# Two-batch network: tree-routed expert projections, full attention, and blockwise head attention

A Trainium2 kernel in Tile, and a series of changes to it. Each change is traced through the code, then its result is given.

Each batch of 2048 tokens is normalised and routed through three decision trees. GPSIMD indirect DMAs scatter its rows into 31 tiles of 128 slots in `XS[0]` or `XS[1]`, `mlp` runs each tile through its leaf's weights into `YS`, and `ungather` fetches the results as keys, values and queries. `ffn_s` and `ffn_o` compute softmax attention block by block; `head_load` to `head_out` run the second attention head by head, with exponentials from `head_exp` feeding `head_pv`. `Plan` sorts traced steps by (time, index) and interleaves them with the main loops, while `manual()` names PE, Activation and DVE as hand-scheduled engines. Data dependencies and slots (22 for `k4`, two for the PSUM tag `M`) are tracked automatically; manual dependencies make each `xs` load wait for all sixteen scatters, and `issue_after` edges order the GPSIMD queue.

## The inputs

The reference program's inputs, by name, type and shape:

~~~text
L0_attn_x: float32 [2, 2048, 256]
L0_attn_Wq: float32 [256, 256]
L0_attn_bq: float32 [256]
L0_attn_Wk: float32 [256, 256]
L0_attn_bk: float32 [256]
L0_attn_Wv: float32 [256, 256]
L0_attn_bv: float32 [256]
L0_attn_Wo: float32 [256, 256]
L0_attn_bo: float32 [256]
L0_attn_rel_bias: float32 [32, 16]
L0_attn_W1: float32 [256, 256]
L0_attn_b1: float32 [256]
L0_attn_W2: float32 [256, 256]
L0_attn_b2: float32 [256]
L0_ffn_q_node_w: float32 [15, 256]
L0_ffn_q_node_b: float32 [15]
L0_ffn_q_w1: float32 [16, 256, 64]
L0_ffn_q_b1: float32 [16, 64]
L0_ffn_q_w2: float32 [16, 64, 256]
L0_ffn_q_b2: float32 [16, 256]
L0_ffn_k_node_w: float32 [15, 256]
L0_ffn_k_node_b: float32 [15]
L0_ffn_k_w1: float32 [16, 256, 64]
L0_ffn_k_b1: float32 [16, 64]
L0_ffn_k_w2: float32 [16, 64, 256]
L0_ffn_k_b2: float32 [16, 256]
L0_ffn_v_node_w: float32 [15, 256]
L0_ffn_v_node_b: float32 [15]
L0_ffn_v_w1: float32 [16, 256, 64]
L0_ffn_v_b1: float32 [16, 64]
L0_ffn_v_w2: float32 [16, 64, 256]
L0_ffn_v_b2: float32 [16, 256]
~~~

## The kernel

This version passes the check below. Parts that the changes do not touch are left out, as marked.

~~~python
from contextlib import ExitStack
import numpy as np
import concourse.bass as bass
from concourse import mybir
F32 = mybir.dt.float32
F32R = mybir.dt.float32r
BF = mybir.dt.bfloat16
U32 = mybir.dt.uint32
AF = mybir.ActivationFunctionType
ALU = mybir.AluOpType
AX = mybir.AxisListType
DRAM = bass.MemoryType.DRAM
PSUM = bass.MemoryType.PSUM
P = 128
S = 2048
D = 256
NB = 16
NF = 3
NL = 16
NN = 15
NT = 31
NOV = NT - NL
SL = NT * P
W1C = 132
WC = W1C + D
WB = 4
VA = 17
FK, FV, FQ = 0, 1, 2
LEAD = 3
ORDER = ((FK, FV, FQ), (FK, FQ, FV))
class Net:
    def __init__(self, tc, ctx, I, out):
        self.tc, self.nc, self.I, self.out = tc, tc.nc, I, out
        pool = lambda n, b, **k: ctx.enter_context(tc.tile_pool(name=n, bufs=b, **k))
        self.const = pool("const", 1)
        self.sb = pool("sb", 2)
        self.ps = pool("ps", 2, space=PSUM)
        self.dr = pool("dr", 1, space=DRAM)
        self.st = [dict() for _ in range(2)]
        dd = lambda n, s, dt=F32: self.dr.tile(s, dt, name=n)
        self.X1 = [dd(f"x1{b}", [S, D]) for b in range(2)]
        self.X2 = [dd(f"x2{b}", [S, D]) for b in range(2)]
        self.H = [dd(f"hh{b}", [S, D]) for b in range(2)]
        self.QD = [dd(f"qd{b}", [2, D, S]) for b in range(2)]
        self.KD = [dd(f"kd{b}", [2, D, S]) for b in range(2)]
        self.VD = [dd(f"vd{b}", [S, NB * VA]) for b in range(2)]
        self.NBD = [dd(f"nbd{b}", [S, D]) for b in range(2)]
    def at(self, t):
        self.tc.cur_priority = int(t)
    def k4(self, name):
        return self.sb.tile([P, 1024], F32, name=name, tag="k4", bufs=22)
    def psT(self, name="psT", tag="A"):
        if tag == "M":
            return self.psM(name)[:, :512]
        return self.ps.tile([P, 512], F32, name=name, tag="A", bufs=4)
    def psM(self, name="psM"):
        return self.ps.tile([P, 1024], F32, name=name, tag="M", bufs=2)
    def row(self, name, shape=(P, D)):
        return self.sb.tile(list(shape), F32, name=name, tag="row", bufs=10)
    def setup(self):
        nc, I, c = self.nc, self.I, self.const
        def load(name, shape, src, eng=None):
            t = c.tile(shape, F32, name=name)
            (eng or nc.sync).dma_start(t, src)
            return t
        self.ident = load("ident", [P, P], I["ident"])
        self.nwT = load("nwT", [P, 2, NF * NN], I["node_wT"].rearrange("(c p) n -> p c n", p=P))
        nb = load("nb", [P, NF * NN], I["node_b"].broadcast_to((P, NF * NN)))
        self.nnb = c.tile([P, NF * NN], F32, name="nnb")
        nc.vector.tensor_scalar(self.nnb, nb, -1.0, None, ALU.mult)
        self.iot = load("iot", [P, 64], I["iot"])
        tri32 = load("tri32", [P, P], I["tri"])
        self.tri = c.tile([P, P], BF, name="trib")
        nc.vector.tensor_copy(self.tri, tri32)
        self.onesb = c.tile([P, P], BF, name="onesb")
        nc.vector.memset(self.onesb, 1.0)
        self.iovf = load("iovf", [P, NOV * NL], I["iovf"])
        self.wbase = load("wbase", [P, NF * NOV], I["wbase"])
        self.il128 = load("il128", [P, NF * NL], I["il128"])
        self.mhalf = c.tile([P, 16], F32, name="mhalf")
        nc.vector.memset(self.mhalf, -0.5)
        self.hid = []
        for k in range(4):
            h = c.tile([P, P], F32, name=f"hid{k}")
            nc.vector.memset(h[64:P, :], 0.0)
            nc.vector.memset(h[64:65, :], 1.0)
            self.hid.append(h)
        self.hidn = 0
        self.wb = []
        for k in range(WB):
            w = c.tile([P, 2, WC], F32, name=f"wb{k}")
            nc.gpsimd.memset(w[64:P, :, W1C:], 0.0)
            self.wb.append(w)
        self.wn = 0
        self.XS = [self.dr.tile([SL, D], F32, name=f"xs{k}") for k in range(2)]
        self.YS = [[self.dr.tile([SL, D], F32, name=f"ys{b}{f}") for f in range(NF)] for b in range(2)]
        self.qka = [None] * 3
        self.gates = []
    def zero_slots(self, k):
        nc = self.nc
        if k == 0:
            self.zero = self.row("zero")
            nc.gpsimd.memset(self.zero, 0.0)
        x = self.XS[k].rearrange("(a p) d -> p a d", p=P)
        for a in range(0, NT, 8):
            m = min(8, NT - a)
            nc.sync.dma_start(x[:, a : a + m], self.zero[:, None, :].broadcast_to((P, m, D)))
    def late_setup(self):
        nc, I, c = self.nc, self.I, self.const
        def load(name, shape, src):
            t = c.tile(shape, F32, name=name)
            nc.sync.dma_start(t, src)
            return t
        ch = "(c p) n -> p c n"
        self.WqT = load("WqT", [P, 2, D], I["WqT"].rearrange(ch, p=P))
# ... lines 116 to 124 left out
        ones = c.tile([P, 16], F32, name="ones")
        nc.vector.memset(ones, 1.0)
        zeros = c.tile([P, 16], F32, name="zeros")
        nc.vector.memset(zeros, 0.0)
        self.zrow = self.dr.tile([1, S], F32, name="zrow")
        nc.sync.dma_start(self.zrow.rearrange("o (p a) -> (o p) a", p=P), zeros)
        self.one = self.dr.tile([1, S], F32, name="oned")
        nc.sync.dma_start(self.one.rearrange("o (p a) -> (o p) a", p=P), ones)
        self.w12 = self.sb.tile([P, 4, D], F32, name="w12", tag="h4", bufs=1)
        w1, w2 = self.w12[:, 0:2], self.w12[:, 2:4]
        self.b1 = b1 = self.sb.tile([P, 2], F32, name="b1", tag="b1", bufs=1)
# ... lines 136 to 139 left out
        self.W12 = c.tile([P, 2, D], F32, name="W12")
        for m in range(2):
            ps = self.psT("psw", "bg")
            for k in range(2):
                nc.tensor.matmul(ps[:, :D], w1[:, k, m * P : (m + 1) * P], w2[:, k, :], start=k == 0, stop=k == 1)
            nc.vector.tensor_copy(self.W12[:, m, :], ps[:, :D])
            yield
        ps = self.psT("psw", "bg")
        for k in range(2):
            nc.tensor.matmul(ps[:, :D], b1[:, k : k + 1].broadcast_to((P, P)), w2[:, k, :], start=k == 0, stop=k == 1)
        nc.vector.tensor_tensor(self.b12, ps[:, :D], self.b12, ALU.add)
        yield
    def pool(self, m):
        if self.gates:
            self.gates[1] = m.ins
    def stats(self, x, mv):
        st = self.sb.tile([P, 6], F32, name="bnst", tag="bnst", bufs=3)
        self.nc.vector.bn_stats(st, x)
        self.nc.vector.bn_aggr(mv, st)
    def rstd(self, mv, n, eps):
        r = self.sb.tile([P, n], F32, name="rstd", tag=f"rstd{n}", bufs=5)
        v = self.sb.tile([P, n], F32, name="veps", tag=f"veps{n}", bufs=5)
        self.nc.vector.tensor_scalar(v, mv, eps, None, ALU.add)
        self.pool(self.nc.gpsimd.tensor_tensor(r, v, self.mhalf[:, :n], ALU.pow))
        return r
    def route_load(self, b, g, src):
        st = self.st[b]
        xt = self.k4("xn").rearrange("p (i d) -> p i d", i=4)
        st.setdefault("xn", [None] * 4)[g] = xt
        self.nc.sync.dma_start(xt, src[g * 512 : (g + 1) * 512].rearrange("(i p) d -> p i d", p=P))
    def layer_norm(self, x, mv, r):
        for i in range(4):
            (self.nc.gpsimd if i == 3 else self.nc.vector).tensor_scalar(
                x[:, i], x[:, i], mv[:, i, 0:1], r[:, i : i + 1], ALU.subtract, ALU.mult
            )
            if i < 2:
                yield
    def route_group(self, b, g, tag="bg"):
        nc = self.nc
        st = self.st[b]
        if g == 0:
            st["bits"] = self.sb.tile([P, NB, NF * NN], BF, name="bits", tag="bits", bufs=1)
        xt = st["xn"][g]
        mv = self.sb.tile([P, 4, 2], F32, name="mv", tag="mv4", bufs=5)
        for i in range(4):
            self.stats(xt[:, i], mv[:, i])
            if i < 3:
                yield
        r = self.rstd(mv[:, :, 1], 4, 1e-5)
        yield
        yield from self.layer_norm(xt, mv, r)
        xT = self.k4("xT").rearrange("p (c t) -> p c t", c=2)
        for c in range(2):
            yield
            pt = self.psT("ptr", tag)
            for i in range(4):
                nc.tensor.transpose(pt[:, i * P : (i + 1) * P], xt[:, i, c * P : (c + 1) * P], self.ident)
            nc.scalar.copy(xT[:, c, :], pt)
        yield
        sc = self.psT("psc", "bg")
        for i in range(4):
            for c in range(2):
                nc.tensor.matmul(
                    sc[:, i * 64 : i * 64 + NF * NN], xT[:, c, i * P : (i + 1) * P], self.nwT[:, c, :],
                    start=c == 0, stop=c == 1,
                )
        nc.vector.tensor_tensor(
            st["bits"][:, 4 * g : 4 * g + 4, :],
            sc[:, :256].rearrange("p (i n) -> p i n", i=4)[:, :, : NF * NN],
            self.nnb[:, None, :].broadcast_to((P, 4, NF * NN)),
            ALU.is_ge,
        )
    def route_sort(self, b, f0=0, f1=NF):
# ... lines 213 to 215 left out
        G = NB * n
        bits = st["bits"].rearrange("p i (f n) -> p i f n", f=NF)[:, :, f0:f1]
        def shape(t, s):
            k = "abc"[: len(s) - 1]
            pat = "p (%s) -> p %s" % (" ".join(k), " ".join(k))
            return t[:, : int(np.prod(s[1:]))].rearrange(pat, **dict(zip(k, s[1:])))
        def T(name, s, dt=F32, bufs=1):
            m = int(np.prod(s[1:])) * NF // n
            return shape(self.sb.tile([P, m], dt, name=name, tag=name, bufs=bufs), s)
        def R(n, s):
            return shape(self.k4(n), s)
# ... lines 227 to 242 left out
        W = n * NL
# ... lines 244 to 303 left out
        for f in range(f0, f1):
            st["pos", f] = pos[:, :, f - f0 : f - f0 + 1]
        for f in range(f0, f1):
            st["ph", f] = st.get(("ph", f), 0) + 1
        yield
        le = R("le", [P, n * NOV, NL])
# ... lines 310 to 318 left out
        wix = T("wix", [P, n * NOV], U32, 4)
        v.tensor_tensor(wix, lf, self.wbase[:, f0 * NOV : f1 * NOV], ALU.add)
        for f in range(f0, f1):
            st["wix", f] = wix[:, (f - f0) * NOV : (f - f0 + 1) * NOV]
    def xs(self, b, f):
        return self.XS[(NF * b + ORDER[b].index(f)) % 2]
    def scatter(self, b, f, i):
        tc, st = self.tc, self.st[b]
        ws = st.setdefault(("ws", f, st["ph", f]), [])
        with ExitStack() as after:
            for g in self.gates + [m.ins for m in ws[:1]]:
                after.enter_context(tc.issue_after(g))
            m = self.nc.gpsimd.indirect_dma_start(
                out=self.xs(b, f), out_offset=bass.IndirectOffsetOnAxis(ap=st["pos", f][:, i], axis=0),
                in_=st["xn"][i // 4][:, i % 4], in_offset=None,
            )
        key = f"xs{f}_{b}_{st['ph', f]}"
        tc.declare_no_dep(m.ins, group=key, reason="the rows are distinct slots")
        tc.add_to_no_dep_group(key, m.ins)
        ws.append(m)
    def mlp(self, b, f, u, tags=("bg", "bg", "bg")):
        nc, st = self.nc, self.st[b]
        ts = [t for t in (2 * u, 2 * u + 1) if t < NT]
        n = len(ts)
        xs = self.sb.tile([P, 2, D], F32, name="xs", tag="xs", bufs=3)
        ld = nc.sync.dma_start(
            xs[:, :n], self.xs(b, f)[2 * u * P : (2 * u + n) * P].rearrange("(t p) d -> p t d", p=P)
        )
        for m in st["ws", f, st["ph", f]]:
            info = mybir.DependencyInfo(mybir.DependencyClass.Sync, mybir.DependencyReason.DATA)
            self.tc.add_manual_dep(ld.ins, m.ins.name, info, reason="rows of every scatter")
        w = self.wb[self.wn % WB]
        w2 = w[:, :, W1C:]
        self.wn += 1
        wt = self.I["wt"]
        if 2 * u < NL:
            l0 = f * NL + 2 * u
            nc.sync.dma_start(w[:, :, :W1C], wt[l0 : l0 + 2, :, :W1C].rearrange("t p d -> p t d"))
            self.wdma = nc.sync.dma_start(w2[0:65], wt[l0 : l0 + 2, :65, W1C:].rearrange("t p d -> p t d"))
        else:
            for k, t in enumerate(ts):
                c = t - NL
                with self.tc.issue_after(self.wdma.ins):
                    l = nc.sync.value_load(st["wix", f][0:1, c : c + 1], min_val=f * NL, max_val=f * NL + NL - 1)
                self.wdma = nc.sync.dma_start(w[:, k], wt[bass.ds(l, 1)].rearrange("t p d -> p (t d)"))
        yield
        pt = self.psT("pxt", tags[0])
        for k in range(n):
            for c in range(2):
                nc.tensor.transpose(pt[:, (2 * k + c) * P : (2 * k + c + 1) * P], xs[:, k, c * P : (c + 1) * P], self.ident)
        xT = self.sb.tile([P, 512], F32, name="mxT", tag="mxT", bufs=2)
        nc.scalar.copy(xT[:, : n * 256], pt[:, : n * 256])
        yield
        p1 = self.psT("p1", tags[1])
        for c in range(2):
            for k in range(n):
                nc.tensor.matmul(
                    p1[64 * k : 64 * k + 64, :P], w[:, k, c * 64 : c * 64 + 64], xT[:, (2 * k + c) * P : (2 * k + c + 1) * P],
                    start=c == 0, stop=c == 1,
                )
        hs = []
        for k in range(n):
            h = self.hid[self.hidn % 4]
            self.hidn += 1
            q = slice(64 * k, 64 * k + 64)
            nc.scalar.activation(h[0:64, :], p1[q, :P], AF.Relu, bias=w[q, k, P : P + 1])
            hs.append(h)
        yield
        p2 = self.psT("p2", tags[2])
        for k in range(n):
            nc.tensor.matmul(p2[:, k * D : (k + 1) * D], hs[k], w2[:, k, :], start=True, stop=True)
        y = self.sb.tile([P, 2, D], F32, name="y", tag="ys", bufs=2)
        nc.scalar.copy(y[:, :n].rearrange("p t d -> p (t d)"), p2[:, : n * D])
        nc.sync.dma_start(
            self.YS[b][f][2 * u * P : (2 * u + n) * P].rearrange("(t p) d -> p t d", p=P), y[:, :n]
        )
    def ungather(self, b, f, i, t):
        with ExitStack() as after:
            for g in self.gates:
                after.enter_context(self.tc.issue_after(g))
            self.gathered = self.nc.gpsimd.indirect_dma_start(
                out=t, out_offset=None, in_=self.YS[b][f],
                in_offset=bass.IndirectOffsetOnAxis(ap=self.st[b]["pos", f][:, i], axis=0),
            )
    def ffn_kst(self, b, i):
        st = self.st[b]
        if i % 4 == 0:
            st["kst", i // 4] = self.k4("kst").rearrange("p (i d) -> p i d", i=4)
        self.ungather(b, FK, i, st["kst", i // 4][:, i % 4])
    def ffn_k(self, b, i0):
        nc, st = self.nc, self.st[b]
        j = i0 // 4
        if i0 % 4 == 0:
            for n in ("kh", "kl"):
                st[n, j] = self.k4(n).bitcast(F32R).rearrange("p (c k) -> p c k", c=2)
        pt = self.psT("pkt")
        p4 = pt.rearrange("p (c i t) -> p c i t", c=2, i=2)
        for k in range(2):
            for c in range(2):
                nc.tensor.transpose(p4[:, c, k], st["kst", j][:, i0 % 4 + k, c * P : (c + 1) * P], self.ident)
        ks = slice(i0 % 4 * P, (i0 % 4 + 2) * P)
        p3 = pt.rearrange("p (c k) -> p c k", c=2)
# ... lines 421 to 423 left out
    def ffn_vst(self, b, i):
        st = self.st[b]
        if i % 4 == 0:
            st["vst", i // 4] = self.k4("vst").rearrange("p (i d) -> p i d", i=4)
        self.ungather(b, FV, i, st["vst", i // 4][:, i % 4])
# ... lines 429 to 444 left out
    def ffn_s(self, b, i):
# ... lines 446 to 450 left out
        for c in range(2):
            nc.tensor.transpose(pt[:, c * P : (c + 1) * P], qr[:, c * P : (c + 1) * P], self.ident)
        qh = self.sb.tile([P, 2, P], F32R, name="qh", tag="qh", bufs=2)
        ql = self.sb.tile([P, 2, P], F32R, name="ql", tag="ql", bufs=2)
# ... lines 455 to 458 left out
        m2 = self.sb.tile([P, 2], F32, name="m2", tag="m2", bufs=2)
        sh = []
        for h in range(2):
            yield
            ps = self.psM("s")
            for n, (q, c, r) in enumerate(terms):
                if n == 3:
                    yield
                for k in range(2):
                    nc.tensor.matmul(
                        ps[:, k * 512 : k * 512 + 512], q[:, c, :], st[r, 2 * h + k][:, c, :],
                        start=n == 0, stop=n == len(terms) - 1,
                    )
            nc.vector.tensor_reduce(m2[:, h : h + 1], ps, AX.X, ALU.max)
            sh.append(ps)
        nm = self.sb.tile([P, 1], F32, name="nm", tag="nm", bufs=2)
        nc.vector.tensor_reduce(nm, m2, AX.X, ALU.max)
        nc.vector.tensor_scalar(nm, nm, -1.0 / 16, None, ALU.mult)
        yield
        z2 = self.sb.tile([P, 2], F32, name="z2", tag="z2", bufs=3)
        pr = []
        for h in range(2):
            p = self.sb.tile([P, 1024], F32, name="pr", tag="P", bufs=6)
            nc.scalar.activation(p, sh[h], AF.Exp, bias=nm, scale=1.0 / 16, accum_out=z2[:, h : h + 1])
            pr.append(p)
            st["pr", i] = pr, z2
            yield
    def ffn_o(self, b, i, src, dst):
        nc, st = self.nc, self.st[b]
        pr, z2 = st.pop(("pr", i))
        xr = self.row("xr")
        nc.sync.dma_start(xr, src[i * P : (i + 1) * P])
        acc = None
        def tr(g):
            tp = self.psT("ppt", "A")
            for k in range(4):
                kb = 4 * g + k
                nc.tensor.transpose(tp[:, k * P : (k + 1) * P], pr[kb // 8][:, kb % 8 * P : (kb % 8 + 1) * P], self.ident)
            ph = self.sb.tile([P, 512], F32R, name="ph", tag="ph", bufs=3)
            pl = self.sb.tile([P, 512], F32R, name="pl", tag="pl", bufs=3)
            nc.scalar.copy(ph, tp)
            nc.vector.tensor_tensor(pl, tp, ph.bitcast(F32), ALU.subtract)
            return ph, pl
        def mm(g, ph, pl):
            for k in range(4):
                kb = 4 * g + k
                for n, (p, r) in enumerate(((ph, "vh"), (ph, "vl"), (pl, "vh"))):
                    nc.tensor.matmul(
                        acc[:, :D], p[:, k * P : (k + 1) * P], st[r, g][:, k, :],
                        start=kb == 0 and n == 0, stop=kb == 15 and n == 2,
                    )
# ... lines 510 to 523 left out
        z = self.sb.tile([P, 1], F32, name="z", tag="z", bufs=2)
# ... lines 525 to 530 left out
    def mid_prep(self, b, g):
        nc = self.nc
        h = self.sb.tile([P, 4, D], F32, name="h", tag="h4", bufs=1)
        nc.sync.dma_start(h, self.X1[b][g * 512 : (g + 1) * 512].rearrange("(i p) d -> p i d", p=P))
        yield
        mv = self.sb.tile([P, 4, 2], F32, name="mv", tag="mv4", bufs=5)
        for i in range(4):
            self.stats(h[:, i], mv[:, i])
            if i < 3:
                yield
        r = self.rstd(mv[:, :, 1], 4, 1e-5)
        yield
        yield from self.layer_norm(h, mv, r)
        hT = self.k4("hT").rearrange("p (c t) -> p c t", c=2)
        for c in range(2):
            yield
            pt = self.psT("pht", "bg")
            for i in range(4):
                nc.tensor.transpose(pt[:, i * P : (i + 1) * P], h[:, i, c * P : (c + 1) * P], self.ident)
            nc.scalar.copy(hT[:, c, :], pt)
        yield
        for i in range(4):
            nc.gpsimd.tensor_tensor(h[:, i], h[:, i], self.bo, ALU.add)
        nc.sync.dma_start(self.H[b][g * 512 : (g + 1) * 512].rearrange("(i p) d -> p i d", p=P), h)
        for w, (wt, dst) in enumerate(((self.WqT, self.QD), (self.WkT, self.KD))):
            for m in range(2):
                ps = self.psT("pqk", "bg")
                for c in range(2):
                    nc.tensor.matmul(ps, wt[:, c, m * P : (m + 1) * P], hT[:, c, :], start=c == 0, stop=c == 1)
                hi = self.sb.tile([P, 512], F32R, name="qhi", tag="xs", bufs=3)
                lo = self.sb.tile([P, 512], F32R, name="qlo", tag="ys", bufs=2)
                bias = self.bqk[:, w, m : m + 1]
                nc.scalar.activation(hi, ps, AF.Identity, bias=bias)
                nc.vector.scalar_tensor_tensor(lo, ps, bias, hi.bitcast(F32), ALU.add, ALU.subtract)
                rows = slice(m * P, (m + 1) * P)
                nc.sync.dma_start(dst[b][0, rows, g * 512 : (g + 1) * 512], hi.bitcast(F32))
                nc.sync.dma_start(dst[b][1, rows, g * 512 : (g + 1) * 512], lo.bitcast(F32))
                yield
        for i in range(4):
            ps = self.psT("pv", "bg")
            for c in range(2):
                nc.tensor.matmul(ps[:, :D], hT[:, c, i * P : (i + 1) * P], self.WvT[:, c, :], start=c == 0, stop=c == 1)
            va = self.sb.tile([P, NB, VA], F32, name="va", tag="va", bufs=2)
            nc.gpsimd.memset(va[:, :, 16:17], 1.0)
            nc.vector.tensor_tensor(
                va[:, :, 0:16], ps[:, :D].rearrange("p (c d) -> p c d", d=16),
                self.bv.rearrange("p (c d) -> p c d", d=16), ALU.add,
            )
            t = (4 * g + i) * P
            nc.sync.dma_start(self.VD[b][t : t + P], va.rearrange("p c e -> p (c e)"))
            yield
    def head_load(self, b, h, parts=2):
        nc, st = self.nc, self.st[b]
        v = self.sb.tile([P, NB * VA + 16], F32, name="vv", tag="vv", bufs=3)
        nc.vector.memset(v[:, NB * VA :], 0.0)
        nc.sync.dma_start(v[:, : NB * VA], self.VD[b][h * P : (h + 1) * P])
        st["vv", h] = v
        sl = (b * NB + h) % 3
        if b == 0 and h < 3:
            ts = []
            for k in range(4):
                t = self.k4("qka")
                nc.gpsimd.memset(t, 0.0)
                if k >= 2:
                    nc.sync.dma_start(t[48:49], self.one[:, :1024])
                ts.append(t.bitcast(F32R))
            self.qka[h] = ts
        qka = self.qka[sl]
        tok = slice(h * P, (h + 1) * P)
        for w, src in ((0, self.QD[b]), (1, self.KD[b])):
            for e in range(2):
                t = qka[2 * w + e].bitcast(F32).rearrange("r (c t) -> r c t", c=8)
                for r, hl in ((0, 0), (16, 1 - w), (32, w)):
                    nc.sync.dma_start(
                        t[r : r + 16], src[hl, e * P : (e + 1) * P, tok].rearrange("(c d) t -> d c t", d=16)
                    )
        for e in range(2):
            nc.sync.dma_start(qka[e][48:49].bitcast(F32), self.zrow[:, :1024])
        st["q", h] = qka
        st["mx", h] = self.sb.tile([P, NB, 4], F32, name="mx", tag="mx", bufs=3)[:, :, :parts]
# ... lines 611 to 624 left out
    def head_shift(self, b, h):
        nc, st = self.nc, self.st[b]
        qka = st["q", h]
        m = self.sb.tile([P, NB], F32, name="m16", tag="m16", bufs=2)
# ... lines 629 to 632 left out
        mr = self.sb.tile([NB, P], F32R, name="mr", tag="mr", bufs=2)
# ... lines 634 to 638 left out
    def head_exp(self, b, h, kb, wide=False):
        nc, st = self.nc, self.st[b]
        qka = st["q", h]
        st["pt", h, kb] = []
        for k in range(2):
            pt = self.sb.tile([P, 1024], F32, name="pt", tag="P", bufs=6)
            st["pt", h, kb].append(pt)
            pw = self.psM("pst") if wide else None
            for j in range(2):
                js = slice(j * 512, j * 512 + 512)
                ps = pw[:, js] if wide else self.psT("pst")
                nc.tensor.matmul(
                    ps, qka[2 + kb // 8][:, kb % 8 * P : (kb % 8 + 1) * P], qka[k][:, js], start=True, stop=True
                )
                if not wide:
                    nc.scalar.activation(pt[:, js], ps, AF.Exp)
                elif j == 1:
                    nc.scalar.activation(pt, pw, AF.Exp)
                yield
    def head_pv(self, b, h, kb):
        nc, st = self.nc, self.st[b]
        if kb == 0:
            st["pacc", h] = self.psT("pacc", "A")
        acc = st["pacc", h]
        pt = st.pop(("pt", h, kb))
        for j in range(4):
            nc.tensor.matmul(
                acc[32 * j : 32 * j + 32, :], st["vv", h][:, kb * VA : kb * VA + 32],
                pt[j // 2][:, j % 2 * 512 : j % 2 * 512 + 512],
                start=kb == 0, stop=kb == NB - 1, tile_position=(0, 32 * j),
            )
    def head_bias(self, b, h):
        nc, st = self.nc, self.st[b]
        tb = self.sb.tile([P, 3, P], F32, name="tb", tag="tb", bufs=2)
        nc.sync.dma_start(tb, self.I["toep"][h])
        vn = self.row("vn", (P, NB, 16))
        nc.sync.dma_start(
            vn, self.VD[b].rearrange("t (c e) -> (t c) e", e=VA)[h * S : (h + 1) * S, 0:16].rearrange("(j p) d -> p j d", p=P)
        )
        yield
        vf = vn.rearrange("p j d -> p (j d)")
        ps = self.psT("pnb", "bg")
        nc.tensor.matmul(ps[:, :256], tb[:, 1], vf, start=True, stop=False)
        nc.tensor.matmul(ps[:, 16:256], tb[:, 0], vf[:, 0:240], start=False, stop=False)
        nc.tensor.matmul(ps[:, 0:240], tb[:, 2], vf[:, 16:256], start=False, stop=True)
        nb = self.row("nbt", (P, NB, 16))
        nc.scalar.copy(nb.rearrange("p j d -> p (j d)"), ps[:, :256])
        nc.sync.dma_start(
            self.NBD[b].rearrange("t (c d) -> (t c) d", d=16)[h * S : (h + 1) * S].rearrange("(j p) d -> p j d", p=P), nb
        )
        yield
        sv = self.sb.tile([P, 2, 16], F32, name="sv", tag="sv", bufs=2)
        v3 = st["vv", h][:, : NB * VA].rearrange("p (c e) -> p e c", e=VA)[:, 0:16, :]
        nc.vector.tensor_reduce(sv[:, 0], v3, AX.X, ALU.add)
        nc.vector.tensor_scalar(sv[:, 1], sv[:, 0], self.rb[:, 1, h : h + 1], None, ALU.mult)
        nc.vector.tensor_scalar(sv[:, 0], sv[:, 0], self.rb[:, 0, h : h + 1], None, ALU.mult)
        yield
        pf = self.psT("pf", "bg")
        for k in range(2):
            nc.tensor.matmul(pf[:, :16], self.far[:, k], sv[:, k], start=k == 0, stop=k == 1)
        fs = self.sb.tile([P, 16], F32, name="fs", tag="fs", bufs=2)
        nc.vector.tensor_copy(fs, pf[:, :16])
        st["fs", h] = fs
    def head_out(self, b, h):
# ... lines 703 to 705 left out
        ac = self.sb.tile([P, 512], F32, name="ac", tag="mxT", bufs=2)
# ... lines 707 to 722 left out
        rz = self.sb.tile([P, 4, 4, 1], F32, name="rz", tag="rz", bufs=2)
# ... lines 724 to 730 left out
        for x, y, wt, nm in ((a, hb, self.WoT, "pwo"), (hb, nb, self.W12, "pw12")):
# ... lines 732 to 744 left out
            mv = self.sb.tile([P, 2], F32, name="mv1", tag="mv1", bufs=2)
            self.stats(a, mv)
            r = self.sb.tile([P, 1], F32, name="r1", tag="r1", bufs=2)
# ... lines 748 to 752 left out
class Plan:
    def __init__(self):
        self.steps, self.n = [], 0
    def add(self, t, f):
        self.steps.append((t, len(self.steps), f))
        self.n = -1
    def spread(self, fs, t0, t1):
        for k, f in enumerate(fs):
            self.add(t0 + (t1 - t0) * k / len(fs), f)
    def gen(self, g, ts):
        for t in ts:
            self.add(t, lambda: next(g, None))
    def run(self, pos):
        if self.n < 0:
            self.steps.sort(key=lambda p: p[:2])
            self.n = 0
        while self.n < len(self.steps) and self.steps[self.n][0] <= pos:
            self.steps[self.n][2]()
            self.n += 1
    def flush(self):
        self.run(float("inf"))
def line(t0, t1, n):
    return [t0 + (t1 - t0) * k / n for k in range(n)]
def build(tc, I, out):
    with ExitStack() as ctx:
        n = Net(tc, ctx, I, out)
        xin = [I["x"][b * S : (b + 1) * S] for b in range(2)]
        xout = [out[b * S : (b + 1) * S] for b in range(2)]
        manual = lambda: tc.manual_schedule(engines={mybir.EngineType.PE, mybir.EngineType.Activation, mybir.EngineType.DVE})
        def scatters(b, f):
            return [lambda i=i: n.scatter(b, f, i) for i in range(NB)]
        def route(p, b, g, t, d=1):
            p.gen(n.route_group(b, g), [t + d * x for x in (0, 0.07, 0.14, 0.21, 0.4, 0.47, 0.54, 0.75, 0.82, 0.95)])
        def prep(p, b, g, t, d=1):
            ts = (0, 0.25, 0.3, 0.35, 0.4, 0.62, 0.67, 0.72, 0.9, 0.96, 1.03, 1.1, 1.2, 1.3, 1.4, 1.48, 1.56, 1.64, 1.7)
            p.gen(n.mid_prep(b, g), [t + d * x for x in ts])
        def sort(p, b, t0, t1):
            p.gen(n.route_sort(b), line(t0, t1, 24))
        def mlps(p, b, spans):
            for f, (t0, t1) in zip(ORDER[b], spans):
                d = (t1 - t0) / 16
                for u in range(16):
                    t = t0 + u * d
                    p.gen(n.mlp(b, f, u), [t - 3 * d, t - 1.33 * d, t - 0.67 * d, t])
        def stage(blocks, plan, hooks):
            N = len(blocks)
            o = [n.ffn_o(b, i, src, dst) for b, i, src, dst in blocks]
            s = [n.ffn_s(b, i) for b, i, _, _ in blocks]
            pos = [0.0]
            def go(k, part, g, cost):
                next(g, None)
                pos[0] += cost
                for f in hooks.get((k, part), ()):
                    f()
                plan.run(pos[0])
            none = iter(())
            S = lambda k: s[k] if k < N else none
            def start():
                for k in range(5):
                    next(s[k])
                for k in range(2):
                    next(s[k])
                yield
                for k in range(2):
                    for p in range(6):
                        next(s[k])
                        yield
                    next(s[2 + k])
                    yield
                next(o[0])
                yield
            def loop():
                for k in range(N):
                    pos[0] = float(k)
                    go(k, "S0a", S(k + 2), 0.105)
                    go(k, "tr1", o[k], 0.035)
                    go(k, "mm0", o[k], 0.105)
                    go(k, "S0b", S(k + 2), 0.105)
                    if k > 0:
                        go(k, "q", S(k + 3), 0.02)
                    go(k, "tr2", o[k], 0.035)
                    go(k, "S1a", S(k + 2), 0.105)
                    go(k, "tr3", o[k], 0.035)
                    go(k, "S1b", S(k + 2), 0.105)
                    go(k, "mm1", o[k], 0.105)
                    go(k, "mm2", o[k], 0.105)
                    go(k, "exp0", S(k + 2), 0)
                    go(k, "tr0", o[k + 1] if k + 1 < N else none, 0.035)
                    go(k, "exp1", S(k + 2), 0)
                    go(k, "g", S(k + 5), 0)
                    go(k, "mm3", o[k], 0.1)
            return start, loop
        def values(b, j):
            return [lambda i=i: n.ffn_v(b, i) for i in range(4 * j, 4 * j + 4)]
        def keys(b):
            return [lambda i=i: n.ffn_k(b, i) for i in range(0, NB, 2)]
        def change(p):
            k, v = keys(1), [values(1, j) for j in range(4)]
            p.spread([lambda i=i: n.ffn_kst(1, i) for i in range(NB)], 9.5, 13)
            p.spread([lambda i=i: n.ffn_vst(1, i) for i in range(8)], 13.6, 14.4)
            p.spread([lambda i=i: n.ffn_vst(1, i) for i in range(8, NB)], 14.6, 15.4)
            return {
                (13, "mm3"): k[0:4], (14, "S0a"): k[4:6], (14, "tr1"): k[6:8],
                (15, "S1b"): v[0], (15, "mm3"): v[1], (16, "S0a"): v[2], (16, "mm0"): v[3],
            }
        plan = Plan()
        put = plan.add
        def sroute(b, t0, t1, t2):
            for g in range(4):
                gg = n.route_group(b, g, "A")
                put(t0 + (t1 - t0) * g / 4, lambda gg=gg: list(gg))
            if b:
                put(t2, lambda: list(n.route_sort(b)))
                return
            k, qv = n.route_sort(b, 0, 1), n.route_sort(b, 1, NF)
            for j, g in enumerate((k, qv)):
                put(t2 + j, lambda g=g: [next(g, None) for _ in range(22)])
                put(t2 + 2, lambda g=g: list(g))
        def xload(b, src, gs=range(4)):
            for g in gs:
                n.route_load(b, g, src)
        blocks = lambda src, dst: [(b, i, src[b], dst[b]) for b in range(2) for i in range(NB)]
        pa = Plan()
        ha = change(pa)
        start, loop = stage(blocks(xin, n.X1), pa, ha)
        put(0, lambda: xload(0, xin[0]))
        put(1, n.setup)
        sroute(0, 2, 12, 12)
        plan.spread([lambda k=k: n.zero_slots(k) for k in range(2)], 4, 5)
        for f, t in zip(ORDER[0], (30, 50, 98)):
            plan.spread(scatters(0, f), t, t + 16)
        for j, f in enumerate(ORDER[0]):
            dt = 45 / 16
            for u in range(16):
                g = n.mlp(0, f, u, ("M", "A", "A"))
                t = 52 + 45 * j + u * dt
                plan.gen(g, [max(52 + 45 * j, t - 2 * dt)] + [t + k * dt / 3 for k in range(3)])
        put(80, lambda: xload(1, xin[1]))
        sroute(1, 84, 100, 104)
        plan.spread([lambda i=i: n.ffn_kst(0, i) for i in range(NB)], 100, 110)
        plan.spread(keys(0), 120, 130)
        plan.spread([lambda i=i: n.ffn_vst(0, i) for i in range(NB)], 144, 160)
        for j in range(4):
            plan.spread(values(0, j), 164 + 2 * j, 166 + 2 * j)
        plan.gen(start(), line(190, 200, 20))
        plan.flush()
        with manual():
            n.gates = [n.gathered.ins, n.gathered.ins]
            for f, t in zip(ORDER[1], (0, 1.3, 5.5)):
                pa.spread(scatters(1, f), t, t + 1.3)
            pa.gen(n.late_setup(), (0.2, 1, 1.2, 1.4))
            mlps(pa, 1, ((2.5, 5.5), (5.5, 8.5), (8.5, 12)))
            for g in range(4):
                prep(pa, 0, g, 16.2 + 1.4 * g)
# ... lines 907 to 909 left out
            NH = len(seq)
            bias = [n.head_bias(b, h) for b, h in seq]
            shift = [n.head_shift(b, h) for b, h in seq]
            outs = [n.head_out(b, h) for b, h in seq]
            maxs = [iter([lambda s=s, u=u: n.head_max(*seq[s], u) for u in range(32)]) for s in range(NH)]
            pa.add(18.2, lambda: n.head_load(0, 0, 4))
            pa.gen(bias[0], (18.3, 20, 20.4, 20.6))
            pa.spread([lambda u=u: n.head_max(0, 0, u) for u in range(64)], 19, 30)
            pa.gen(shift[0], (30.5, 30.8))
            pa.add(30.3, lambda: n.head_load(0, 1))
            pa.spread([lambda: next(maxs[1])()] * (2 * LEAD), 30.8, 32)
            loop()
            pa.flush()
            pb, pc = Plan(), Plan()
            hc = change(pc)
            start, loop = stage(blocks(n.X2, xout), pc, hc)
            start = start()
            prep(pb, 1, 3, 0.2, 0.6)
            for g in range(4):
                pb.add(4 * g + 4.9, lambda g=g: n.route_load(0, g, n.X2[0]))
                route(pb, 0, g, 4 * g + 5.2, 0.6)
            sort(pb, 0, 18, 20)
            for f, t in zip(ORDER[0], (20, 21.1, 24.4)):
                pb.spread(scatters(0, f), t, t + 1)
            mlps(pb, 0, ((21.7, 24.5), (24.5, 27.5), (27.5, 30.6)))
            pb.spread([lambda i=i: n.ffn_kst(0, i) for i in range(NB)], 25, 27)
            pb.spread([lambda i=i: n.ffn_vst(0, i) for i in range(8)], 28, 29)
            for g, t in enumerate((26, 27.5, 29.2)):
                pb.add(t, lambda g=g: n.route_load(1, g, n.X2[1]))
                route(pb, 1, g, t + 0.3, 0.4)
            pb.spread(keys(0), 31.1, 31.6)
            pb.spread([lambda i=i: n.ffn_vst(0, i) for i in range(8, NB)], 31.6, 31.9)
            pb.gen(start, (31.5, 31.7, 31.76, 31.82, 31.88))
            nout = {0: 1, 2: 1, 3: 1, 5: 1, 6: 1, 8: 1, 9: 1, 10: 1, 12: 1}
            pv = None
            for s, (b, h) in enumerate(seq):
                def do_max():
                    if s + 1 < NH:
                        f = next(maxs[s + 1], None) or (s + 2 < NH and next(maxs[s + 2], None))
                        if f:
                            f()
                for kb in range(NB):
                    e = n.head_exp(b, h, kb, s == NH - 1 and kb < 12)
                    next(e, None)
                    do_max()
                    pb.run(s + kb / NB)
                    next(e, None)
                    next(e, None)
                    do_max()
                    next(e, None)
                    next(e, None)
                    if pv:
                        n.head_pv(*pv)
                    pv = (b, h, kb)
                    if s > 0 and kb in nout:
                        next(outs[s - 1], None)
                    if s + 1 < NH:
                        if kb in (15 - LEAD, 16 - LEAD):
                            next(shift[s + 1], None)
                        if kb in (4, 8, 11, 13):
                            next(bias[s + 1], None)
                    if kb == 1 and s + 2 < NH:
                        n.head_load(*seq[s + 2])
            pb.flush()
            for _ in range(2):
                next(start)
            n.head_pv(*pv)
            v = sum((values(0, j) for j in range(4)), [])
            for k, _ in enumerate(start):
                for f in v[2 * k : 2 * k + 2]:
                    f()
            for f in v[2 * k + 2 :]:
                f()
            pc.gen(outs[-1], line(0, 1, 9))
            pc.add(1.3, lambda: n.route_load(1, 3, n.X2[1]))
            route(pc, 1, 3, 1.6, 1)
            sort(pc, 1, 2.8, 5)
            for f, t in zip(ORDER[1], (5, 6.3, 8.6)):
                pc.spread(scatters(1, f), t, t + 1.2)
            mlps(pc, 1, ((7, 9.2), (9.2, 11.4), (11.4, 13.4)))
            loop()
            pc.flush()
_BT = (8, 12, 16, 23, 32, 46, 64, 91)
def _bucket(n):
    m = abs(n)
    r = m if m < 8 else 7 + sum(m >= t for t in _BT)
    return min(r, 15) + (16 if n < 0 else 0)
def host(inputs):
    a = {k: np.ascontiguousarray(v) for k, v in inputs.items()}
    A = lambda n: a["L0_attn_" + n]
# ... lines 1000 to 1002 left out
    I = {}
    I["x"] = A("x").reshape(2 * S, D)
    I["node_wT"] = np.concatenate([Fn(p, "node_w") for p in order], 0).T
    I["node_b"] = np.concatenate([Fn(p, "node_b") for p in order], 0)[None]
    wt = np.zeros((NF, NL, P, WC), f32)
    for f, p in enumerate(order):
        w1, b1, w2, b2 = (Fn(p, n) for n in ("w1", "b1", "w2", "b2"))
# ... lines 1010 to 1038 left out
    I["iovf"] = np.tile(np.repeat(np.arange(NOV), NL).astype(f32), (P, 1))
    I["wbase"] = np.tile(NL * np.repeat(np.arange(NF), NOV), (P, 1)).astype(f32)
    I["il128"] = np.tile(128.0 * np.arange(NL), (P, NF)).astype(f32)
    return {k: np.ascontiguousarray(v) for k, v in I.items()}
def kernel(**inputs):
# ... lines 1044 to 1048 left out
    I = {n: nc.dram_tensor(n, v.shape, mybir.dt.from_np(v.dtype), kind="ExternalInput").ap() for n, v in arrays.items()}
    out = nc.dram_tensor("out", (2 * S, D), F32, kind="ExternalOutput").ap()
# ... lines 1051 to 1055 left out
~~~

## The check

Each version is built for the chip and then run in the instruction-level simulator with its race detector on. The run must end, and the outputs must be finite and agree with the reference within bounds. A version can fail by a data race (a PSUM bank conflict among them), a semaphore race, a deadlock, NaN or inf, wrong values, a read of memory that it has not written, or a refusal by the build. The simulator fills memory that was never written with NaN and refuses most reads of bytes that still belong to an earlier tile. Tile gives a tile its slot at its first write; tiles of one tag take their slots in the order in which the code first writes them, while other ready work may be reordered; a deadlock over slots is found when the kernel is built.

## Change 1, to the kernel above

~~~diff
--- before.py
+++ after.py
@@ -784,7 +784,7 @@
         def route(p, b, g, t, d=1):
             p.gen(n.route_group(b, g), [t + d * x for x in (0, 0.07, 0.14, 0.21, 0.4, 0.47, 0.54, 0.75, 0.82, 0.95)])
         def prep(p, b, g, t, d=1):
-            ts = (0, 0.25, 0.3, 0.35, 0.4, 0.62, 0.67, 0.72, 0.9, 0.96, 1.03, 1.1, 1.2, 1.3, 1.4, 1.48, 1.56, 1.64, 1.7)
+            ts = (0, 0.25, 0.3, 0.35, 0.4, 0.55, 0.6, 0.65, 0.85, 0.92, 1, 1.1, 1.2, 1.3, 1.4, 1.48, 1.56, 1.64, 1.7)
             p.gen(n.mid_prep(b, g), [t + d * x for x in ts])
         def sort(p, b, t0, t1):
             p.gen(n.route_sort(b), line(t0, t1, 24))
@@ -928,10 +928,10 @@
             for g in range(4):
                 pb.add(4 * g + 4.9, lambda g=g: n.route_load(0, g, n.X2[0]))
                 route(pb, 0, g, 4 * g + 5.2, 0.6)
-            sort(pb, 0, 18, 20)
-            for f, t in zip(ORDER[0], (20, 21.1, 24.4)):
+            sort(pb, 0, 18, 19.6)
+            for f, t in zip(ORDER[0], (19.7, 20.8, 24.1)):
                 pb.spread(scatters(0, f), t, t + 1)
-            mlps(pb, 0, ((21.7, 24.5), (24.5, 27.5), (27.5, 30.6)))
+            mlps(pb, 0, ((21.4, 24.2), (24.2, 27.2), (27.2, 30.4)))
             pb.spread([lambda i=i: n.ffn_kst(0, i) for i in range(NB)], 25, 27)
             pb.spread([lambda i=i: n.ffn_vst(0, i) for i in range(8)], 28, 29)
             for g, t in enumerate((26, 27.5, 29.2)):
@@ -939,7 +939,7 @@
                 route(pb, 1, g, t + 0.3, 0.4)
             pb.spread(keys(0), 31.1, 31.6)
             pb.spread([lambda i=i: n.ffn_vst(0, i) for i in range(8, NB)], 31.6, 31.9)
-            pb.gen(start, (31.5, 31.7, 31.76, 31.82, 31.88))
+            pb.gen(start, (31.9,))
             nout = {0: 1, 2: 1, 3: 1, 5: 1, 6: 1, 8: 1, 9: 1, 10: 1, 12: 1}
             pv = None
             for s, (b, h) in enumerate(seq):
@@ -949,7 +949,7 @@
                         if f:
                             f()
                 for kb in range(NB):
-                    e = n.head_exp(b, h, kb, s == NH - 1 and kb < 12)
+                    e = n.head_exp(b, h, kb, s == NH - 1)
                     next(e, None)
                     do_max()
                     pb.run(s + kb / NB)
@@ -971,8 +971,6 @@
                     if kb == 1 and s + 2 < NH:
                         n.head_load(*seq[s + 2])
             pb.flush()
-            for _ in range(2):
-                next(start)
             n.head_pv(*pv)
             v = sum((values(0, j) for j in range(4)), [])
             for k, _ in enumerate(start):
~~~

The change retimes `mid_prep`, moves batch 0's second sort, scatters and `mlps` earlier, leaves one `start` step in the head loop, and makes `head_exp` wide throughout the last head. Two things are to be checked: whether each `psM` slot that `head_exp` and `ffn_s` share is freed before its next writer needs it, and whether `mlp` loads all FK rows from `XS[0]` before FQ scatters overwrite them.

`start` takes one step in the head loop, at 31.9, which `pb.run` reaches at `kb` 15. That step runs part `g` of five blocks of `ffn_s` and part `q` of two; `q` is the part before `S0a` and stops at the `yield` in front of `psM("s")`. So the loop first-writes no `s` tile. Each wide `pw` gets two matmuls and its exponential before the next `pw` begins, so with two slots the third waits only for an exponential already written. After the loop `s[0]` takes its two tiles, and both its exponentials precede the first matmul of `s[1]`.

Batch 0 gives FK index 0 and FQ index 2, both `XS[0]`. For FK d = 2.8/16 = 0.175, so the load of u = 15 stands at 24.025 − 0.525 = 23.5; the first FQ scatter stands at 24.1. It waits for the reads written before it, and `ws[:1]` queues the other fifteen behind it. The Trainium skill's "DMA: Bandwidth & Descriptors" places a DMA's semaphore wait on the issuing sequencer, before dispatch, so none overtakes.

Verdict: it passes the check.

Result: the version passed the check.

## Change 2, on top of change 1

~~~diff
--- before.py
+++ after.py
@@ -151,7 +151,7 @@
         yield
     def pool(self, m):
         if self.gates:
-            self.gates[1] = m.ins
+            self.gates[1] = m
     def stats(self, x, mv):
         st = self.sb.tile([P, 6], F32, name="bnst", tag="bnst", bufs=3)
         self.nc.vector.bn_stats(st, x)
@@ -324,10 +324,9 @@
         return self.XS[(NF * b + ORDER[b].index(f)) % 2]
     def scatter(self, b, f, i):
         tc, st = self.tc, self.st[b]
-        ws = st.setdefault(("ws", f, st["ph", f]), [])
         with ExitStack() as after:
-            for g in self.gates + [m.ins for m in ws[:1]]:
-                after.enter_context(tc.issue_after(g))
+            for g in self.gates:
+                after.enter_context(tc.issue_after(g.ins))
             m = self.nc.gpsimd.indirect_dma_start(
                 out=self.xs(b, f), out_offset=bass.IndirectOffsetOnAxis(ap=st["pos", f][:, i], axis=0),
                 in_=st["xn"][i // 4][:, i % 4], in_offset=None,
@@ -335,18 +334,14 @@
         key = f"xs{f}_{b}_{st['ph', f]}"
         tc.declare_no_dep(m.ins, group=key, reason="the rows are distinct slots")
         tc.add_to_no_dep_group(key, m.ins)
-        ws.append(m)
     def mlp(self, b, f, u, tags=("bg", "bg", "bg")):
         nc, st = self.nc, self.st[b]
         ts = [t for t in (2 * u, 2 * u + 1) if t < NT]
         n = len(ts)
         xs = self.sb.tile([P, 2, D], F32, name="xs", tag="xs", bufs=3)
-        ld = nc.sync.dma_start(
+        nc.sync.dma_start(
             xs[:, :n], self.xs(b, f)[2 * u * P : (2 * u + n) * P].rearrange("(t p) d -> p t d", p=P)
         )
-        for m in st["ws", f, st["ph", f]]:
-            info = mybir.DependencyInfo(mybir.DependencyClass.Sync, mybir.DependencyReason.DATA)
-            self.tc.add_manual_dep(ld.ins, m.ins.name, info, reason="rows of every scatter")
         w = self.wb[self.wn % WB]
         w2 = w[:, :, W1C:]
         self.wn += 1
@@ -393,13 +388,10 @@
             self.YS[b][f][2 * u * P : (2 * u + n) * P].rearrange("(t p) d -> p t d", p=P), y[:, :n]
         )
     def ungather(self, b, f, i, t):
-        with ExitStack() as after:
-            for g in self.gates:
-                after.enter_context(self.tc.issue_after(g))
-            self.gathered = self.nc.gpsimd.indirect_dma_start(
-                out=t, out_offset=None, in_=self.YS[b][f],
-                in_offset=bass.IndirectOffsetOnAxis(ap=self.st[b]["pos", f][:, i], axis=0),
-            )
+        self.gathered = self.nc.gpsimd.indirect_dma_start(
+            out=t, out_offset=None, in_=self.YS[b][f],
+            in_offset=bass.IndirectOffsetOnAxis(ap=self.st[b]["pos", f][:, i], axis=0),
+        )
     def ffn_kst(self, b, i):
         st = self.st[b]
         if i % 4 == 0:
@@ -471,10 +463,10 @@
                     )
             nc.vector.tensor_reduce(m2[:, h : h + 1], ps, AX.X, ALU.max)
             sh.append(ps)
+        yield
         nm = self.sb.tile([P, 1], F32, name="nm", tag="nm", bufs=2)
         nc.vector.tensor_reduce(nm, m2, AX.X, ALU.max)
         nc.vector.tensor_scalar(nm, nm, -1.0 / 16, None, ALU.mult)
-        yield
         z2 = self.sb.tile([P, 2], F32, name="z2", tag="z2", bufs=3)
         pr = []
         for h in range(2):
@@ -897,7 +889,7 @@
         plan.gen(start(), line(190, 200, 20))
         plan.flush()
         with manual():
-            n.gates = [n.gathered.ins, n.gathered.ins]
+            n.gates = [n.gathered, n.gathered]
             for f, t in zip(ORDER[1], (0, 1.3, 5.5)):
                 pa.spread(scatters(1, f), t, t + 1.3)
             pa.gen(n.late_setup(), (0.2, 1, 1.2, 1.4))
~~~

The change removes the manual dependencies of `mlp` loads on scatters, the edge to the first scatter and the gates on `ungather`, stores instruction handles in `gates`, and computes `nm` one step later. Two things are to be checked: whether every `xs` load waits for all scatters that write its `XS` rows, and whether ungated gathers take a GPSIMD queue order in which every slot wait can end.

FQ is `XS[0]` in both batches: index 2 in batch 0, 3 + 1 = 4 in batch 1. Its sixteen scatters each name the whole `self.xs(b, f)` as output, and `declare_no_dep` with the shared `key` removes the edges among them. In the version it starts from, `add_manual_dep` gave the `xs` load a Sync edge to all sixteen. Now only the automatic edge is left, which leads to the latest recorded write, since each names the whole tile. Nothing makes that write wait for all fifteen before it.

The Trainium skill's "DMA: Bandwidth & Descriptors" orders no two DMAs without a wait on a completion semaphore, on one queue or across engines. The dropped `ws[:1]` edge ordered queue places, not completions. Without that edge a scatter can be queued behind the one that the load waits for, so an FQ load on SP can read rows of `XS[0]` while that scatter is still writing: a data race.

The gathers form no circle: their reads of `YS` and `pos` stay tracked, and in `pb` 12 `qka`, 3 `xn`, 4 `kst` and 2 `vst` tiles and one `xT` need at most 22 of 22 `k4` slots.

Verdict: it fails with a data race.

Result: the version failed with a data race.

~~~text
RaceCondition: Single-core race (core 0)
READ(xs0_132) without proper synchronization with prior op WRITE(xs0_132) that updates DMASW2_49 to 512, but this READ only waited on DMASW2_49 >= 496. Both are SDMA packets (numbered per (queue, engine) ring, over the whole run, in the order their producers registered them): prior is packet #250 on SWDGE queue 0 (qPoolDynamic) engine 1; current is packets on HWDGE queue of SP (qSPDynamicHW) engines 0,1,2,3,4,5,6,7,8,9,10,11,12,13,14,15 (#1403 on engine 0): different DMA queues, and nothing but a waited semaphore orders packets across queues. Remedy: wait the earlier DMA's semaphore before iss [cut]
[cut]
~~~

## Change 3, on top of change 1

This one passes the check and is taken as given; later changes start from it.

~~~diff
--- before.py
+++ after.py
@@ -393,13 +393,10 @@
             self.YS[b][f][2 * u * P : (2 * u + n) * P].rearrange("(t p) d -> p t d", p=P), y[:, :n]
         )
     def ungather(self, b, f, i, t):
-        with ExitStack() as after:
-            for g in self.gates:
-                after.enter_context(self.tc.issue_after(g))
-            self.gathered = self.nc.gpsimd.indirect_dma_start(
-                out=t, out_offset=None, in_=self.YS[b][f],
-                in_offset=bass.IndirectOffsetOnAxis(ap=self.st[b]["pos", f][:, i], axis=0),
-            )
+        self.gathered = self.nc.gpsimd.indirect_dma_start(
+            out=t, out_offset=None, in_=self.YS[b][f],
+            in_offset=bass.IndirectOffsetOnAxis(ap=self.st[b]["pos", f][:, i], axis=0),
+        )
     def ffn_kst(self, b, i):
         st = self.st[b]
         if i % 4 == 0:
@@ -471,10 +468,10 @@
                     )
             nc.vector.tensor_reduce(m2[:, h : h + 1], ps, AX.X, ALU.max)
             sh.append(ps)
+        yield
         nm = self.sb.tile([P, 1], F32, name="nm", tag="nm", bufs=2)
         nc.vector.tensor_reduce(nm, m2, AX.X, ALU.max)
         nc.vector.tensor_scalar(nm, nm, -1.0 / 16, None, ALU.mult)
-        yield
         z2 = self.sb.tile([P, 2], F32, name="z2", tag="z2", bufs=3)
         pr = []
         for h in range(2):
~~~

## Change 4, on top of change 3

~~~diff
--- before.py
+++ after.py
@@ -925,10 +925,10 @@
             for g in range(4):
                 pb.add(4 * g + 4.9, lambda g=g: n.route_load(0, g, n.X2[0]))
                 route(pb, 0, g, 4 * g + 5.2, 0.6)
-            sort(pb, 0, 18, 19.6)
-            for f, t in zip(ORDER[0], (19.7, 20.8, 24.1)):
+            sort(pb, 0, 18, 20)
+            for f, t in zip(ORDER[0], (20, 21.1, 24.4)):
                 pb.spread(scatters(0, f), t, t + 1)
-            mlps(pb, 0, ((21.4, 24.2), (24.2, 27.2), (27.2, 30.4)))
+            mlps(pb, 0, ((21.7, 24.5), (24.5, 27.5), (27.5, 30.6)))
             pb.spread([lambda i=i: n.ffn_kst(0, i) for i in range(NB)], 25, 27)
             pb.spread([lambda i=i: n.ffn_vst(0, i) for i in range(8)], 28, 29)
             for g, t in enumerate((26, 27.5, 29.2)):
@@ -936,7 +936,7 @@
                 route(pb, 1, g, t + 0.3, 0.4)
             pb.spread(keys(0), 31.1, 31.6)
             pb.spread([lambda i=i: n.ffn_vst(0, i) for i in range(8, NB)], 31.6, 31.9)
-            pb.gen(start, (31.9,))
+            pb.gen(start, (31.5, 31.7, 31.76, 31.82, 31.88))
             nout = {0: 1, 2: 1, 3: 1, 5: 1, 6: 1, 8: 1, 9: 1, 10: 1, 12: 1}
             pv = None
             for s, (b, h) in enumerate(seq):
~~~

The change moves batch 0's second sort, scatters and `mlps` later and spreads five `start` steps over the last head's loop, where `head_exp` stays wide. Two things are to be checked: whether `mlp` loads all FK rows from `XS[0]` before FQ scatters overwrite them, and whether the PE order lets each `psM` slot shared by `head_exp` and `ffn_s` be freed before its next writer.

FK and FQ of batch 0 are indices 0 and 2, both `XS[0]`. FK has d = 2.8/16 = 0.175, so its last load, u = 15, stands at 24.325 − 0.525 = 23.8. The first FQ scatter stands at 24.4 and waits for those reads, and `ws[:1]` queues the other fifteen behind it. This place holds.

`M` has two slots. The `start` times 31.7, 31.76 and 31.82 are reached at `kb` 12, 13 and 14: `S0a`, `S0b` and `S1a` of block 0. `S0a` takes one slot for the h = 0 scores, which `exp0` frees; that is the sixth `start` step, and the loop runs five. At `kb` 14, still wide, the first `next(e, None)` writes `pw` with its j = 0 matmul and takes the other slot. `pb.run` then writes `S1a`, whose first matmul needs a slot for h = 1.

`pw` is freed by its exponential, which needs the j = 1 matmul. That is written after `pb.run`, and `manual()` keeps PE's written order, so it stands behind the waiting `S1a` matmul. `exp0` comes later still. Neither slot can be freed: the circle is closed.

Verdict: it deadlocks.

Result: the version deadlocked.

~~~text
DeadlockException: Deadlock detected!
Tile s_28727 (needed by I-28728, InstMatmult from kernel.py::465) is waiting for a slot of tag 'M' of pool 'ps' (bufs=2); all of that tag's slots are held by pst_28725, s_28672.
If the tiles on a line above must be live at the same time, raise bufs= for their tag or give some of them another tag.
  line 1046, in kernel: with _tile.TileContext(nc, schedule_with_timeline_sim=True) as tc:
~~~
